# A change to a kernel

A Trainium2 kernel in Tile for eight cores. Each change is traced through the code before it is run; then its result is given, and at the end why.

## The inputs

From the reference program:

~~~python
kernel_name = 'mk_vit_tower_cls_d1_tok_img768_r4_d9675c'
~~~

The reference program's inputs, by name, type and shape, before any split over the cores:

~~~text
x: bfloat16 [128, 3, 64, 64]
cls_tok: bfloat16 [1, 1, 192]
L0_tok_proj_weight: bfloat16 [192, 3, 32, 32]
L0_tok_proj_bias: bfloat16 [192]
L0_tok_pinv: bfloat16 [256, 1024]
L0_attn_w_qkv: bfloat16 [192, 576]
L0_attn_b_qkv: bfloat16 [576]
L0_attn_w_out: bfloat16 [192, 192]
L0_attn_b_out: bfloat16 [192]
L0_ffn_in_weight: bfloat16 [768, 192]
L0_ffn_in_bias: bfloat16 [768]
L0_ffn_out_weight: bfloat16 [768, 192]
~~~

## The kernel

This version passes the check below. Lines that stand in the diff are not repeated here, as marked.

~~~python
import numpy as np
import ml_dtypes
from concourse import bass, mybir
from concourse.libnrt import (
    PhysicalAddress,
    get_dma_mask_from_physical,
    logical_to_physical_core_id,
)
F32 = mybir.dt.float32
BF = mybir.dt.bfloat16
ACTF = mybir.ActivationFunctionType
ALU = mybir.AluOpType
AX = mybir.AxisListType
ENG = mybir.EngineType
def input_shard_spec():
    return {
        "x": (("core_a", "core_b", "hbm"), None, None, None),
# ... lines 18 to 24 stand in the diff
        for par in range(2):
            q = 32 * j + 16 * par
# ... lines 27 to 35 stand in the diff
    out = outs[0]
    x = ins["x"]
    proj, pinv = ins["L0_tok_proj_weight"], ins["L0_tok_pinv"]
    V, S, P_, T = nc.vector, nc.scalar, nc.gpsimd, nc.tensor
    tab = nc.inline_tensor(_tables(), name="ktab")
# ... lines 41 to 49 stand in the diff
        def mmb():
            return pm.tile([128, 1024], BF, name="mm")
        wall = cp.tile([128, 8, 3, 48], BF, name="wall")
        wmine = cp.tile([128, 3, 48], BF, name="wmine")
        fin = [cp.tile([128 if t < 2 else 16, 192], BF, name=f"fin{t}") for t in range(3)]
        allt = [tc.dram_tile([8, 8, 16, 192], BF, name=f"all{t}") for t in range(2)]
        allc = tc.dram_tile([8, 16, 192], BF, name="allc")
        with (
            tc.collective(
                replica_groups=[list(range(8))],
                shared_outs=[wall[:], allt[0][:], allt[1][:], allc[:]],
                sems=3,
            ) as cc,
            tc.manual_schedule(engines=None),
        ):
            s_w, s_0, s_1 = cc.sems
            S.preload_act_table_set("natural_log_exp_and_others")
            pinv_sb = cp.tile([128, 1024], BF, name="pinv_sb")
            proj_sb = cp.tile([72, 2, 1024], BF, name="proj_sb")
            for hh in range(2):
                cs = slice(512 * hh, 512 * hh + 512)
                nc.sync.dma_start(out=pinv_sb[:, cs], in_=pinv[:, cs])
                nc.sync.dma_start(
                    out=proj_sb[:, :, cs],
                    in_=proj[:, :, :, :].rearrange("e c h w -> (e c) (h w)").rearrange("(k p) o -> p k o", k=2)[:, :, cs],
# ... lines 75 to 139 stand in the diff
            def pinv_t(hh):
                pt = mmb()
                for o in range(4):
                    T.transpose(pt[:, 128 * o : 128 * o + 128], pinv_sb[:, 512 * hh + 128 * o : 512 * hh + 128 * o + 128], ident[:])
                V.tensor_copy(out=pinvT[:, 4 * hh : 4 * hh + 4, :], in_=pt[:, 0:512].rearrange("p (o n) -> p o n", o=4))
            def proj_t(o0, n, copy):
                pt = mmb()
                for o in range(n):
                    for k in range(2):
                        T.transpose(
                            pt[:, 144 * o + 72 * k : 144 * o + 72 * k + 72],
                            proj_sb[:, k, 128 * (o0 + o) : 128 * (o0 + o) + 128],
# ... lines 152 to 167 stand in the diff
                base = arm.logical - me
                near, far = [], []
                for r in range(8):
                    ph = logical_to_physical_core_id(base + r, 0, trn_type="TRN2")
                    pa = PhysicalAddress.from_phys(ph)
                    m = get_dma_mask_from_physical(arm.pa.phys, ph)
                    d = bass.Dst(wall[:, me], rid=pa.rid, pnc=pa.pnc, write_sem=s_w.sem)
                    (near if m == 0xFFFF else far).append((m, d))
                fm = far[0][0]
                cc.remote_dma_fused(
                    [
                        bass.RemoteDMATransfer(dma_engine_mask=fm, srcs=[wmine[:]], dsts=[d for _, d in far]),
# ... lines 180 to 202 stand in the diff
                mv = wp.tile([128, 2], F32, name="mv")
                V.bn_aggr(out=mv[0:n], in_=st[0:n])
                return mv
            def ln_rstd(mv, n):
                lt = wp.tile([128, 1], F32, name="lt")
                S.activation(lt[0:n], mv[0:n, 1:2], ACTF.Ln, bias=eps[0:n])
# ... lines 209 to 214 stand in the diff
                    out=z[0:n], in0=src, scalar1=mv[0:n, 0:1], scalar2=rs[0:n, 0:1],
                    op0=ALU.subtract, op1=ALU.mult,
                )
                return z
            def z_transpose(z, n):
                pt = mmb()
                for k in range(2):
                    T.transpose(pt[0:96, n * k : n * k + n], z[0:n, 96 * k : 96 * k + 96], ident[0:n, 0:n])
# ... lines 223 to 319 stand in the diff
                    V.tensor_reduce(out=mx[:, j, :], in_=scj, axis=AX.X, op=ALU.max)
                    T.matmul(
                        scj, lhsT=negid[:], rhs=mx[:, j, :].unsqueeze(2).to_broadcast([128, 8, 17]),
                        start=False, stop=True, skip_group_check=True,
                    )
                    scr = sc[j][:, 0:136].rearrange("p (g r t) -> p g r t", g=4, r=2)
                    S.activation(
                        pr[t][:, :, 32 * j : 32 * j + 32].rearrange("p g (r t) -> p g r t", r=2),
                        scr[:, :, :, t : 16 + t], ACTF.Exp, scale=0.25,
                    )
                    S.activation(pr[t][:, :, 96 + 2 * j : 98 + 2 * j], scr[:, :, :, 16 * (1 - t)], ACTF.Exp, scale=0.25)
            def context(t):
                pt = mmb()
                for g in range(4):
                    T.transpose(pt[:, 128 * g : 128 * g + 128], pr[t][:, g, :], ident[:])
                pT = wp.tile([128, 16, 17], BF, name="pT")
                V.tensor_copy(out=pT[:], in_=pt[:, 0:512].rearrange("p (b r) -> p b r", r=32)[:, :, 0:17])
                sm = mmt()
                T.matmul(sm[0:96, 0:272], lhsT=onesx, rhs=pT[:].rearrange("p b s -> p (b s)"), start=True, stop=True)
                ls = wp.tile([96, 272], F32, name="ls")
                S.activation(ls[:], sm[0:96, 0:272], ACTF.Ln)
                rc = wp.tile([96, 272], F32, name="rc")
                S.activation(rc[:], ls[:], ACTF.Exp, scale=-1.0)
                cx = mmt()
                for h in range(2):
                    T.matmul(
                        cx[0:96, 136 * h : 136 * h + 136],
                        lhsT=vcls[:, 96 * h : 96 * h + 96],
                        rhs=pT[:, 8 * h : 8 * h + 8, :].rearrange("p b s -> p (b s)"),
                        start=h == 0, stop=False, skip_group_check=True,
                    )
                for b8 in range(8):
                    for h in range(2):
                        for j in range(3):
                            T.matmul(
                                cx[32 * j : 32 * j + 32, 136 * h + 17 * b8 : 136 * h + 17 * b8 + 17],
                                lhsT=v2[32 * j : 32 * j + 32, 8 * t + b8, h, :],
                                rhs=pT[32 * j : 32 * j + 32, 8 * h + b8, :],
                                start=False, stop=(b8 == 7 and h == 1), tile_position=(32 * j, 32 * j),
                                skip_group_check=True,
                            )
                V.tensor_tensor(
                    out=ctxT[0:96, :, 136 * t : 136 * t + 136].rearrange("p h (s b) -> p h b s", b=8),
                    in0=cx[0:96, 0:272].rearrange("p (h b s) -> p h b s", h=2, b=8),
# ... lines 364 to 392 stand in the diff
                    hp = mmt()
                    for i in range(3):
                        hc = 3 * g + i
                        for k in range(2):
                            T.matmul(
                                hp[:, n * i : n * i + n],
                                lhsT=w1T[kk(k), k, hc : hc + 763 : 6], rhs=z2T[kk(k), k, o : o + n],
                                start=k == 0, stop=k == 1,
                            )
                    S.activation(
                        gT[:, 3 * g : 3 * g + 3, o : o + n], hp[:, 0 : 3 * n].rearrange("p (i n) -> p i n", i=3), ACTF.Gelu
# ... lines 404 to 413 stand in the diff
                dst = allc[me] if t == 2 else allt[t][me].rearrange("b s e -> s b e")
                ph = logical_to_physical_core_id(base, 0, trn_type="TRN2")
                pa = PhysicalAddress.from_phys(ph)
                cc.remote_dma_fused(
                    [
                        bass.RemoteDMATransfer(
                            dma_engine_mask=get_dma_mask_from_physical(arm.pa.phys, ph),
                            srcs=[fin[t][:]],
                            dsts=[bass.Dst(dst, rid=pa.rid, pnc=pa.pnc, write_sem=sem.sem)],
                        )
                    ]
                )
            TOT = 16 * 4 + 8 * 4
# ... lines 427 to 458 stand in the diff
            norm2(0, mv0, rs0)
            mv1 = outproj(1)
            rs1 = rstd_pool(mv1, 128)
            hidden(0, 128)
            mv2 = outproj(2)
            rs2 = rstd_pool(mv2, 16)
# ... lines 465 to 475 stand in the diff
            for arm in tc.SwitchCoreId([ENG.Pool, ENG.SP, ENG.Activation], n=128):
                send(arm, 1, s_1)
                send(arm, 2, s_1)
                if arm.logical % 8 == 0:
                    cc.wait_inc(s_1, 2 * TOT, acquire=[allt[1][:], allc[:]])
                    store(1, nc.sync, 0, 4)
                    store(1, nc.scalar, 4, 8)
                    nc.sync.dma_start(out=out[:, 0, :].rearrange("(r b) e -> b r e", r=8), in_=allc[:].rearrange("r b e -> b r e"))
~~~

## The check

Each version is built for the chip and then run in the instruction-level simulator with its race detector on. The run must end, and the outputs must be finite and agree with the reference within bounds. A version can fail by a data race, a semaphore race, a deadlock, NaN or inf, wrong values, a read of memory that it has not written, or a refusal by the build. The simulator fills memory that was never written with NaN and refuses most reads of bytes that still belong to an earlier tile. Tile gives a tile its slot at its first write; tiles of one tag take their slots in the order in which the code first writes them, while other ready work may be reordered; a deadlock over slots is found when the kernel is built. The race detector takes semaphore waits and drains, with what follows from them, as order. Queue order serves between TensorE's matmuls and transposes, except in the row-tile case below; on another engine it does not order a compute instruction's write after an earlier compute instruction's read, whatever the distance. It also counts as data races, when nothing orders them, two engines on one PSUM bank and 32-partition quadrant, reads included; two matmuls from different row tiles of one tiling mode into one bank and quadrant; and two Pool instructions in which different Q7 cores both read or both write the same 16 partitions, the cores being counted from each operand's start partition. A wait on an engine's compute instruction covers its earlier compute instructions. Most reads of SBUF or PSUM bytes last written under another tensor's name are refused, padding included.

## Change 1, to the kernel above

~~~diff
--- before.py
+++ after.py
@@ -18,7 +18,7 @@
         "L0_tok_proj_weight": (("core_a", "core_b"), None, None, None),
         "L0_tok_pinv": ("hbm", None),
     }
-TW = 96 + 192 + 2
+TW = 96 + 192 + 384
 def _tables():
     t = np.zeros((128, TW), np.float32)
     for j in range(3):
@@ -27,9 +27,9 @@
             t[q : q + 16, q : q + 16] = 1
             t[96 + 2 * j + par, q : q + 16] = 1
             for h in range(2):
-                c = 96 + 96 * h + q
-                t[96 + 2 * j + par, c : c + 16] = 1
-            t[q : q + 16, 288 + par] = 1
+                c = 96 * h + q
+                t[96 + 2 * j + par, 96 + c : 96 + c + 16] = 1
+                t[:, 288 + 192 * par + c : 288 + 192 * par + c + 16] = 1
     return t.astype(ml_dtypes.bfloat16)
 def kernel(tc, ins, outs):
     nc = tc.nc
@@ -41,9 +41,8 @@
     with (
         tc.sbuf_pool(name="c", bufs=1) as cp,
         tc.sbuf_pool(name="w", bufs=2) as wp,
-        tc.psum_pool(name="pb", bufs=3) as pb,
-        tc.psum_pool(name="ph", bufs=1) as ph_,
-        tc.psum_pool(name="pm", bufs=4) as pm,
+        tc.psum_pool(name="pt", bufs=1) as pt_,
+        tc.psum_pool(name="pm", bufs=5) as pm,
     ):
         def mmt():
             return pm.tile([128, 512], F32, name="mm")
@@ -75,65 +74,78 @@
                 )
             x_sb = cp.tile([128, 3, 512], BF, name="x_sb")
             for ph in range(2):
-                for t in range(2):
-                    nc.sync.dma_start(
-                        out=x_sb[64 * ph + 32 * t : 64 * ph + 32 * t + 32],
-                        in_=x[8 * t : 8 * t + 8, :, :, :]
-                        .rearrange("b c (i g p) w -> g i b c (p w)", i=4, g=2)[ph],
-                    )
+                nc.sync.dma_start(
+                    out=x_sb[64 * ph : 64 * ph + 64],
+                    in_=x[:, :, :, :].rearrange("b c (i g p) w -> g i b c (p w)", i=4, g=2)[ph],
+                )
+            w1_sb = cp.tile([128, 6, 192], BF, name="w1_sb")
+            nc.sync.dma_start(out=w1_sb[:], in_=ins["L0_ffn_in_weight"][:, :].rearrange("(p k) n -> p k n", k=6))
             wqkv = cp.tile([97, 2, 576], BF, name="wqkv")
             nc.sync.dma_start(out=wqkv[0:96], in_=ins["L0_attn_w_qkv"][:, :].rearrange("(k p) n -> p k n", p=96))
-            w1_sb = cp.tile([128, 6, 192], BF, name="w1_sb")
-            nc.sync.dma_start(out=w1_sb[:], in_=ins["L0_ffn_in_weight"][:, :].rearrange("(p k) n -> p k n", k=6))
             wo = cp.tile([97, 2, 192], BF, name="wo")
-            nc.sync.dma_start(out=wo[0:96], in_=ins["L0_attn_w_out"][:, :].rearrange("(k p) n -> p k n", p=96))
             w2 = cp.tile([128, 6, 192], BF, name="w2")
-            nc.sync.dma_start(out=w2[:], in_=ins["L0_ffn_out_weight"][:, :].rearrange("(p k) n -> p k n", k=6))
             w1T = cp.tile([97, 2, 768], BF, name="w1T")
-            warm = cp.tile([128, 512], BF, name="warm")
+            warm = cp.tile([128, 256], BF, name="warm")
             V.memset(warm[:], 0.0)
-            ones = cp.tile([128, 128], BF, name="ones")
-            V.memset(ones[:], 1.0)
             ident = cp.tile([128, 128], BF, name="ident")
             P_.memset(ident[:], 0.0)
             P_.affine_select(
                 out=ident[:], in_=ident[:], compare_op=ALU.not_equal, fill=1.0, base=0,
                 pattern=[[-1, 128]], channel_multiplier=1,
             )
-            cls16 = cp.tile([16, 192], BF, name="cls16")
-            P_.dma_start(out=cls16[:], in_=ins["cls_tok"][0, :, :].to_broadcast([16, 192]))
+            cls = cp.tile([128, 192], BF, name="cls")
+            V.memset(cls[:], 0.0)
+            P_.dma_start(out=cls[0:16, :], in_=ins["cls_tok"][0, :, :].to_broadcast([16, 192]))
             rpb = cp.tile([128, 192], BF, name="rpb")
             V.memset(rpb[:], 0.0)
             P_.dma_start(out=rpb[0:1, :], in_=ins["L0_tok_proj_bias"][:].unsqueeze(0))
             P_.dma_start(out=wqkv[96:97, 1, :], in_=ins["L0_attn_b_qkv"][:].unsqueeze(0))
             ktab = cp.tile([128, TW], BF, name="ktab_sb")
             P_.dma_start(out=ktab[:], in_=tab[:, :])
+            P_.dma_start(out=w1T[96:97, 1, :], in_=ins["L0_ffn_in_bias"][:].unsqueeze(0))
             P_.dma_start(out=wo[96:97, 1, :], in_=ins["L0_attn_b_out"][:].unsqueeze(0))
-            P_.dma_start(out=w1T[96:97, 1, :], in_=ins["L0_ffn_in_bias"][:].unsqueeze(0))
             onesx = ktab[:, 0:96]
             maskv = ktab[96:128, 96:288]
+            mk = ktab[0:97, 288:672].rearrange("p (r n) -> p r n", r=2)
+            nhalf = cp.tile([128, 1], F32, name="nhalf")
+            V.memset(nhalf[:], -0.5)
             eps = cp.tile([128, 1], F32, name="eps")
             V.memset(eps[:], 1e-5)
-            zT = cp.tile([97, 2, 528], BF, name="zT")
+            ones = cp.tile([128, 128], BF, name="ones")
+            V.memset(ones[:], 1.0)
+            zT = cp.tile([97, 2, 640], BF, name="zT")
+            zTc = cp.tile([97, 2, 16], BF, name="zTc")
             ctxT = cp.tile([97, 2, 272], BF, name="ctxT")
             z2T = cp.tile([97, 2, 272], BF, name="z2T")
-            V.memset(zT[96:97, 1, :], 1.0)
+            zgaps = zT[:].rearrange("p k (g n) -> p k g n", n=128)[:, :, 0:5:2]
+            for k in range(2):
+                V.memset(zgaps[:, k], 0.0)
+            V.memset(zT[96:97, 1, 128:256], 1.0)
+            V.memset(zT[96:97, 1, 384:512], 1.0)
+            V.memset(zTc[96:97, 1, :], 1.0)
             V.memset(ctxT[96:97, 1, :], 1.0)
             V.memset(z2T[96:97, 1, :], 1.0)
-            qT = cp.tile([96, 2, 2, 32, 8], BF, name="qT")
+            qT = cp.tile([96, 2, 392], BF, name="qT")
+            kT = cp.tile([96, 2, 2, 34, 8], BF, name="kT")
+            v2 = cp.tile([96, 16, 2, 32], BF, name="v2")
             pr = [cp.tile([128, 4, 128], BF, name=f"pr{t}") for t in range(2)]
             vcls = cp.tile([128, 192], BF, name="vcls")
-            P_.memset(qT[:, :, :, 17:32, :], 0.0)
+            P_.memset(qT[:, :, 272:392], 0.0)
             for t in range(2):
                 P_.memset(pr[t][:, :, 96:128], 0.0)
             P_.memset(vcls[0:96, :], 0.0)
             negid = cp.tile([128, 128], BF, name="negid")
-            P_.tensor_scalar(out=negid[:], in0=ident[:], scalar1=-1.0, scalar2=None, op0=ALU.mult)
-            mask = cp.tile([128, 2], F32, name="mask")
-            wt = ph_.tile([128, 512], F32, name="wt")
+            P_.memset(negid[:], 0.0)
+            P_.affine_select(
+                out=negid[:], in_=negid[:], compare_op=ALU.not_equal, fill=-1.0, base=0,
+                pattern=[[-1, 128]], channel_multiplier=1,
+            )
+            wt = pt_.tile([128, 512], F32, name="wt")
+            tp = [pt_.tile([128, 512], F32, name=f"tp{t}") for t in range(2)]
+            res = [tp[0][:, 0:192], tp[1][:, 0:192], tp[1][0:16, 192:384]]
             def heat(n):
                 for i in range(n):
-                    T.matmul(wt[:, 0:256], lhsT=warm[:, 0:128], rhs=warm[:, 0:256], start=True, stop=True)
+                    T.matmul(wt[:, 0:256], lhsT=warm[:, 0:128], rhs=warm[:], start=True, stop=True)
             heat(10)
             pinvT = cp.tile([128, 8, 128], BF, name="pinvT")
             projT = cp.tile([128, 8, 144], BF, name="projT")
@@ -152,16 +164,22 @@
                             ident[0:72, 0:72],
                         )
                 copy(out=projT[:, o0 : o0 + n, :], in_=pt[:, 0 : 144 * n].rearrange("p (o n) -> p o n", o=n))
-            def fold(o0, n):
-                for o in range(o0, o0 + n):
-                    T.matmul(wps[:, 0:144], lhsT=pinvT[:, o, :], rhs=projT[:, o, :], start=o == 0, stop=o == 7)
             pinv_t(0)
             proj_t(0, 4, S.copy)
             pinv_t(1)
             proj_t(4, 2, V.tensor_copy)
             proj_t(6, 2, S.copy)
+            xo = cp.tile([128, 3, 4, 128], BF, name="xo")
+            def x_order(c, copy):
+                copy(
+                    out=xo[:, c].rearrange("p j (r q) -> p j r q", r=8),
+                    in_=x_sb[:, c, :].rearrange("p (r j q) -> p j r q", r=8, j=4),
+                )
+            x_order(0, V.tensor_copy)
+            x_order(2, S.copy)
             wps = mmt()
-            fold(0, 8)
+            for o in range(8):
+                T.matmul(wps[:, 0:144], lhsT=pinvT[:, o, :], rhs=projT[:, o, :], start=o == 0, stop=o == 7)
             V.tensor_copy(out=wmine[:], in_=wps[:, 0:144].rearrange("p (e c) -> p c e", c=3))
             for arm in tc.SwitchCoreId([ENG.Pool], n=128):
                 me = arm.logical % 8
@@ -180,23 +198,21 @@
                         bass.RemoteDMATransfer(dma_engine_mask=0xFFFF & ~fm, srcs=[wmine[:]], dsts=[d for _, d in near]),
                     ]
                 )
-            xT = cp.tile([128, 3, 512], BF, name="xT")
-            xo = cp.tile([128, 3, 4, 128], BF, name="xo")
-            for c in range(3):
-                xoc = xo[:, c].rearrange("p j (r q) -> p j r q", r=8)
-                xic = x_sb[:, c, :].rearrange("p (r j q) -> p j r q", r=8, j=4)
-                V.tensor_copy(out=xoc, in_=xic)
-            heat(6)
-            for c in range(3):
+            V.memset(wo[0:1, 0, 0:1], 0.0)
+            V.memset(w2[0:1, 0, 0:1], 0.0)
+            nc.sync.dma_start(out=wo[0:96], in_=ins["L0_attn_w_out"][:, :].rearrange("(k p) n -> p k n", p=96))
+            nc.sync.dma_start(out=w2[:], in_=ins["L0_ffn_out_weight"][:, :].rearrange("(p k) n -> p k n", k=6))
+            xT = cp.tile([128, 3, 2, 256], BF, name="xT")
+            x_order(1, V.tensor_copy)
+            heat(4)
+            for c in (0, 2, 1):
                 pt = mmb()
                 for j in range(4):
                     T.transpose(pt[:, 128 * j : 128 * j + 128], xo[:, c, j, :], ident[:])
-                src = pt[:, 0:512].rearrange("p (j g b) -> p j g b", j=4, b=8)
-                dst = xT[:, c, :].rearrange("p (g j b) -> p j g b", j=4, b=8)
-                if c == 1:
-                    V.tensor_copy(out=dst, in_=src)
-                else:
-                    S.copy(out=dst, in_=src)
+                src = pt[:, 0:512].rearrange("p (j g t b) -> p t j g b", j=4, t=2, b=8)
+                for t in range(2):
+                    dst = xT[:, c, t, :].rearrange("p (g j b) -> p j g b", j=4, b=8)
+                    (S.copy if c == 2 else V.tensor_copy)(out=dst, in_=src[:, t])
             def ln_stats(src, n):
                 st = wp.tile([128, 6], F32, name="st")
                 V.bn_stats(out=st[0:n], in_=src)
@@ -209,6 +225,12 @@
                 rs = wp.tile([128, 1], F32, name="rs")
                 S.activation(rs[0:n], lt[0:n], ACTF.Exp, scale=-0.5)
                 return rs
+            def rstd_pool(mv, n):
+                rs = wp.tile([128, 1], F32, name="rs")
+                ve = wp.tile([128, 1], F32, name="lt")
+                V.tensor_scalar(out=ve[0:n], in0=mv[0:n, 1:2], scalar1=1e-5, scalar2=None, op0=ALU.add)
+                P_.tensor_tensor(out=rs[0:n], in0=ve[0:n], in1=nhalf[0:n], op=ALU.pow)
+                return rs
             def ln_apply(src, mv, rs, n):
                 z = wp.tile([128, 192], BF, name="z")
                 V.tensor_scalar(
@@ -223,97 +245,114 @@
                 return pt[0:96, 0 : 2 * n].rearrange("p (k n) -> p k n", k=2)
             def kk(k):
                 return slice(0, 97) if k else slice(0, 96)
-            mv = ln_stats(cls16[:], 16)
+            mv = ln_stats(cls[0:16], 16)
             rs = ln_rstd(mv, 16)
-            zc = ln_apply(cls16[:], mv, rs, 16)
-            V.tensor_copy(out=mask[:], in_=ktab[:, 288:290])
-            def cls_vals():
-                V.tensor_copy(out=zT[0:96, :, 256:272], in_=z_transpose(zc, 16))
+            zc = ln_apply(cls[0:16], mv, rs, 16)
+            wkm = cp.tile([97, 2, 2, 192], BF, name="wkm")
+            for k in range(2):
+                P_.tensor_tensor(
+                    out=wkm[kk(k), k], in0=wqkv[kk(k), k, 192:384].unsqueeze(1).to_broadcast([97 if k else 96, 2, 192]),
+                    in1=mk[kk(k)], op=ALU.mult,
+                )
+            def w1_transpose(k, copy):
+                pt = mmb()
+                for h in range(6):
+                    T.transpose(pt[0:96, 128 * h : 128 * h + 128], w1_sb[:, h, 96 * k : 96 * k + 96], ident[:])
+                copy(
+                    out=w1T[0:96, k, :].rearrange("p (n h) -> p h n", h=6),
+                    in_=pt[0:96, 0:768].rearrange("p (h n) -> p h n", h=6),
+                )
+            w1_transpose(0, S.copy)
+            heat(3)
+            cc.wait_inc(s_w, 64, acquire=[wall[:]])
+            def tokens(t):
+                T.matmul(res[t], lhsT=ones[:], rhs=rpb[:], start=True, stop=False, skip_group_check=True)
+                for ck in range(6):
+                    c, ph = ck // 2, ck % 2
+                    T.matmul(
+                        res[t].rearrange("p (a e) -> p a e", a=4),
+                        lhsT=xT[:, c, t, 128 * ph : 128 * ph + 128],
+                        rhs=wall[:].rearrange("p (a h) c e -> p a h c e", h=2)[:, :, ph, c, :],
+                        start=False, stop=ck == 5, skip_group_check=True,
+                    )
+            def cls_rows():
+                T.matmul(res[2], lhsT=ident[:, 0:16], rhs=cls[:], start=False, stop=True, skip_group_check=True)
+                V.tensor_copy(out=zTc[0:96], in_=z_transpose(zc, 16))
+                cp_ = mmt()
+                for g in range(6):
+                    for k in range(2):
+                        w = wqkv[kk(k), k, 96 * g : 96 * g + 96] if g < 2 else wkm[kk(k), k, g % 2, 96 * (g // 2 - 1) : 96 * (g // 2)]
+                        T.matmul(cp_[0:96, 16 * g : 16 * g + 16], lhsT=w, rhs=zTc[kk(k), k, :], start=k == 0, stop=k == 1)
                 vcp = mmt()
                 for k in range(2):
                     T.matmul(
                         vcp[96:128, 0:192],
-                        lhsT=zT[kk(k), k, 256:257].to_broadcast([97 if k else 96, 32]),
+                        lhsT=zTc[kk(k), k, 0:1].to_broadcast([97 if k else 96, 32]),
                         rhs=wqkv[kk(k), k, 384:576],
                         start=k == 0, stop=k == 1, tile_position=(0, 96),
                     )
+                V.tensor_copy(out=qT[:, :, 128:144], in_=cp_[0:96, 0:32].rearrange("p (h n) -> p h n", h=2))
+                V.tensor_copy(
+                    out=kT[:, :, :, 16:18, :].rearrange("p h r s b -> p (h r) (s b)"),
+                    in_=cp_[0:96, 32:96].rearrange("p (g n) -> p g n", g=4),
+                )
                 V.tensor_tensor(out=vcls[96:128, :], in0=vcp[96:128, 0:192], in1=maskv, op=ALU.mult)
-            def w1_transpose(k):
-                pt = mmb()
-                for h in range(6):
-                    T.transpose(pt[0:96, 128 * h : 128 * h + 128], w1_sb[:, h, 96 * k : 96 * k + 96], ident[:])
-                S.copy(
-                    out=w1T[0:96, k, :].rearrange("p (n h) -> p h n", h=6),
-                    in_=pt[0:96, 0:768].rearrange("p (h n) -> p h n", h=6),
-                )
-            cc.wait_inc(s_w, 64, acquire=[wall[:]])
-            h1 = [cp.tile([128, 192], F32, name=f"h1_{t}") for t in range(2)]
-            kT = cp.tile([96, 2, 2, 2, 17, 8], BF, name="kT")
-            v2 = cp.tile([96, 16, 2, 32], BF, name="v2")
-            def tokens(t):
-                tp = mmt()
-                T.matmul(tp[:, 0:192], lhsT=ones[:, 0:128], rhs=rpb[:], start=True, stop=False)
-                for ck in range(6):
-                    c, ph = ck // 2, ck % 2
-                    T.matmul(
-                        tp[:, 0:192].rearrange("p (a e) -> p a e", a=4),
-                        lhsT=xT[:, c, 256 * ph + 128 * t : 256 * ph + 128 * t + 128],
-                        rhs=wall[:].rearrange("p (a h) c e -> p a h c e", h=2)[:, :, ph, c, :],
-                        start=False, stop=ck == 5,
-                    )
-                return tp
             def z_store(t, z):
-                ztv = z_transpose(z, 128)
-                V.tensor_copy(out=zT[0:96, :, 128 + 144 * t : 256 + 144 * t], in_=ztv)
-                S.copy(out=zT[0:96, :, 400 * t : 400 * t + 128], in_=ztv)
+                V.tensor_copy(out=zT[0:96, :, 128 + 256 * t : 256 + 256 * t], in_=z_transpose(z, 128))
             def qk(t):
-                rhs = lambda k: zT[kk(k), k, 128 + 136 * t : 264 + 136 * t]
-                def proj_to(p, o, c0):
+                sl = slice(18, 34) if t else slice(0, 16)
+                def to(p, o, w):
                     for k in range(2):
-                        T.matmul(p[0:96, o : o + 136], lhsT=wqkv[kk(k), k, c0 : c0 + 96], rhs=rhs(k), start=k == 0, stop=k == 1)
-                qp, k0, k1 = mmt(), mmt(), mmt()
+                        T.matmul(
+                            p[0:96, o : o + 128], lhsT=w(k), rhs=zT[kk(k), k, 128 + 256 * t : 256 + 256 * t],
+                            start=k == 0, stop=k == 1,
+                        )
+                kps = []
                 for h in range(2):
-                    proj_to(qp, 136 * h, 96 * h)
-                proj_to(k0, 0, 192)
-                proj_to(k1, 0, 288)
-                S.copy(out=qT[:, :, t, 0:17, :], in_=qp[0:96, 0:272].rearrange("p (h s b) -> p h s b", h=2, b=8))
-                for h, kp in ((0, k0), (1, k1)):
+                    kp = mmt()
                     for par in range(2):
-                        dst, src = kT[:, h, t, par, :, :], kp[0:96, 0:136].rearrange("p (s b) -> p s b", b=8)
-                        if h:
-                            S.mul(out=dst, in_=src, mul=mask[0:96, par : par + 1])
-                        else:
-                            V.tensor_scalar(out=dst, in0=src, scalar1=mask[0:96, par : par + 1], scalar2=None, op0=ALU.mult)
+                        to(kp, 128 * par, lambda k: wkm[kk(k), k, par, 96 * h : 96 * h + 96])
+                    kps.append(kp)
+                qp = mmt()
+                for h in range(2):
+                    to(qp, 128 * h, lambda k: wqkv[kk(k), k, 96 * h : 96 * h + 96])
+                for h in range(2):
+                    (S.copy if h else V.tensor_copy)(
+                        out=kT[:, h, :, sl, :], in_=kps[h][0:96, 0:256].rearrange("p (r s b) -> p r s b", r=2, b=8)
+                    )
+                S.copy(out=qT[:, :, 8 * sl.start : 8 * sl.stop], in_=qp[0:96, 0:256].rearrange("p (h n) -> p h n", h=2))
             def vals(t):
                 vp = mmt()
+                wv = lambda k, j, par: wqkv[kk(k), k, 384:576].rearrange("p (h j r d) -> p j r h d", h=2, j=3, r=2)[:, j, par]
+                ov = vp[:].rearrange("p (b h r d) -> p b r h d", b=8, h=2, r=2)
                 for b8 in range(8):
-                    for k in range(2):
-                        for j in range(3):
-                            T.matmul(
-                                vp[32 * j : 32 * j + 32, 64 * b8 : 64 * b8 + 64].rearrange("p (h n) -> p h n", h=2),
-                                lhsT=zT[kk(k), k, 272 * t + b8 : 272 * t + 249 + b8 : 8],
-                                rhs=wqkv[kk(k), k, 384:576].rearrange("p (h n) -> p h n", h=2)[:, :, 32 * j : 32 * j + 32],
-                                start=k == 0, stop=k == 1,
-                                tile_position=(0, 32 * j),
-                            )
-                for par in range(2):
-                    src = vp[0:96, :].rearrange("p (b h r d) -> p r (b h) d", b=8, h=2, r=2)[:, par]
-                    dst = v2[:, 8 * t : 8 * t + 8, :, 16 * par : 16 * par + 16].rearrange("p b h d -> p (b h) d")
-                    S.mul(out=dst, in_=src, mul=mask[0:96, par : par + 1])
-            def softmax(t):
-                sc = [pb.tile([128, 512], F32, name="sc") for j in range(3)]
+                    for par in range(2):
+                        o = 256 * t + (0 if par else 128) + b8
+                        for k in range(2):
+                            for j in range(3):
+                                T.matmul(
+                                    ov[32 * j : 32 * j + 32, b8, par],
+                                    lhsT=zT[kk(k), k, o : o + 249 : 8], rhs=wv(k, j, par),
+                                    start=k == 0, stop=k == 1, tile_position=(0, 32 * j),
+                                )
+                S.copy(out=v2[:, 8 * t : 8 * t + 8, :, :].rearrange("p b h n -> p (b h n)"), in_=vp[0:96, :])
+            def scores(t):
+                sc = [mmt() for j in range(3)]
                 for g in range(4):
                     h, s = g // 2, g % 2
                     for c in range(4):
+                        o = 136 * t + 4 * s + c
                         for j in range(3):
                             T.matmul(
                                 sc[j][32 * c : 32 * c + 32, 34 * g : 34 * g + 34].rearrange("p (r t) -> p r t", r=2),
-                                lhsT=qT[32 * j : 32 * j + 32, h, t, :, 4 * s + c],
-                                rhs=kT[32 * j : 32 * j + 32, h, t, :, :, 4 * s + c],
+                                lhsT=qT[32 * j : 32 * j + 32, h, o : o + 249 : 8],
+                                rhs=kT[32 * j : 32 * j + 32, h, :, 17 * t : 17 * t + 17, 4 * s + c],
                                 start=g == 0, stop=False,
                                 tile_position=(32 * j, 32 * c),
                                 skip_group_check=True,
                             )
+                return sc
+            def softmax(t, sc):
                 mx = wp.tile([128, 3, 8], BF, name="mx")
                 for j in range(3):
                     scj = sc[j][:, 0:136].rearrange("p (g t) -> p g t", t=17)
@@ -364,29 +403,18 @@
                     in1=rc[:].rearrange("p (h b s) -> p h b s", h=2, b=8),
                     op=ALU.mult,
                 )
-            h2 = [cp.tile([128, 192], F32, name=f"h2_{t}") for t in range(3)]
             def nn(t):
                 return 128 if t < 2 else 16
             def outproj(t):
                 n = nn(t)
-                ap = mmt()
                 o = (0, 144, 128)[t]
                 for k in range(2):
-                    T.matmul(ap[0:n, 0:192], lhsT=ctxT[kk(k), k, o : o + n], rhs=wo[kk(k), k, :], start=k == 0, stop=k == 1)
-                V.tensor_tensor(out=h2[t][0:n], in0=ap[0:n, 0:192], in1=(h1[t][:] if t < 2 else cls16[:]), op=ALU.add)
-                return ln_stats(h2[t][0:n], n)
+                    T.matmul(res[t], lhsT=ctxT[kk(k), k, o : o + n], rhs=wo[kk(k), k, :], start=False, stop=k == 1, skip_group_check=True)
+                return ln_stats(res[t], n)
             def norm2(t, mv, rs):
                 n = nn(t)
-                z = ln_apply(h2[t][0:n], mv, rs, n)
+                z = ln_apply(res[t], mv, rs, n)
                 V.tensor_copy(out=z2T[0:96, :, 128 * t : 128 * t + n], in_=z_transpose(z, n))
-            nhalf = cp.tile([128, 1], F32, name="nhalf")
-            P_.memset(nhalf[:], -0.5)
-            def rstd_pool(mv, n):
-                ve = wp.tile([128, 1], F32, name="lt")
-                V.tensor_scalar(out=ve[0:n], in0=mv[0:n, 1:2], scalar1=1e-5, scalar2=None, op0=ALU.add)
-                rs = wp.tile([128, 1], F32, name="rs")
-                P_.tensor_tensor(out=rs[0:n], in0=ve[0:n], in1=nhalf[0:n], op=ALU.pow)
-                return rs
             gT = cp.tile([128, 6, 272], BF, name="gT")
             def hidden(o, n):
                 for g in range(2):
@@ -404,10 +432,9 @@
                     )
             def final(t):
                 n = nn(t)
-                fp = mmt()
                 for hc in range(6):
-                    T.matmul(fp[0:n, 0:192], lhsT=gT[:, hc, 128 * t : 128 * t + n], rhs=w2[:, hc, :], start=hc == 0, stop=hc == 5)
-                V.tensor_tensor(out=fin[t][0:n], in0=fp[0:n, 0:192], in1=h2[t][0:n], op=ALU.add)
+                    T.matmul(res[t], lhsT=gT[:, hc, 128 * t : 128 * t + n], rhs=w2[:, hc, :], start=False, stop=hc == 5, skip_group_check=True)
+                V.tensor_copy(out=fin[t][0:n], in_=res[t])
             def send(arm, t, sem):
                 me = arm.logical % 8
                 base = arm.logical - me
@@ -427,32 +454,32 @@
             outv = out[:, 1:17, :].rearrange("(r t b) s e -> t r b (s e)", r=8, t=2)
             def store(t, eng, r0, r1):
                 eng.dma_start(out=outv[t, r0:r1], in_=allt[t][r0:r1].rearrange("r b s e -> r b (s e)"))
-            tps = [tokens(0), tokens(1)]
-            cls_vals()
-            heat(6)
+            tokens(0)
+            tokens(1)
             mvs, rss = [None, None], [None, None]
-            mvs[0] = ln_stats(tps[0][:, 0:192], 128)
+            mvs[0] = ln_stats(res[0], 128)
             rss[0] = ln_rstd(mvs[0], 128)
-            mvs[1] = ln_stats(tps[1][:, 0:192], 128)
-            z0 = ln_apply(tps[0][:, 0:192], mvs[0], rss[0], 128)
+            cls_rows()
+            heat(4)
+            mvs[1] = ln_stats(res[1], 128)
+            z0 = ln_apply(res[0], mvs[0], rss[0], 128)
             rss[1] = ln_rstd(mvs[1], 128)
-            S.copy(out=h1[0][:], in_=tps[0][:, 0:192])
             z_store(0, z0)
             heat(2)
-            z1 = ln_apply(tps[1][:, 0:192], mvs[1], rss[1], 128)
+            z1 = ln_apply(res[1], mvs[1], rss[1], 128)
             qk(0)
-            S.copy(out=h1[1][:], in_=tps[1][:, 0:192])
             z_store(1, z1)
             vals(0)
-            softmax(0)
+            sc0 = scores(0)
             qk(1)
+            softmax(0, sc0)
             vals(1)
             context(0)
-            softmax(1)
-            w1_transpose(0)
+            sc1 = scores(1)
+            softmax(1, sc1)
             mv0 = outproj(0)
             rs0 = ln_rstd(mv0, 128)
-            w1_transpose(1)
+            w1_transpose(1, S.copy)
             heat(4)
             context(1)
             S.preload_act_table_set("gelu_and_others")
@@ -465,11 +492,12 @@
             norm2(1, mv1, rs1)
             norm2(2, mv2, rs2)
             final(0)
-            for arm in tc.SwitchCoreId([ENG.Pool, ENG.SP], n=128):
+            for arm in tc.SwitchCoreId([ENG.Pool, ENG.SP, ENG.Activation], n=128):
                 send(arm, 0, s_0)
                 if arm.logical % 8 == 0:
                     cc.wait_inc(s_0, TOT, acquire=[allt[0][:]])
-                    store(0, nc.sync, 0, 8)
+                    store(0, nc.sync, 0, 4)
+                    store(0, nc.sync, 4, 8)
             hidden(128, 144)
             final(1)
             final(2)
~~~

### Trace

1. The diff, hunk by hunk.
 - Table: `TW` goes from 98+192 columns to 672; two 192-wide parity masks start at column 288.
 - PSUM: `pb`, `ph`, `pm` (3+1+4) become `pt` (wt, tp0, tp1) and `pm` with 5.
 - Loads: `x_sb` takes two DMAs instead of four; `wo` and `w2` load later, behind a small memset.
 - `cls` is a zero-filled 128-row tile. `zT` becomes 640 wide with zero gaps; `zTc`, `wkm`, `nhalf` are added or moved.
 - `qT` becomes `[96, 2, 392]`, `kT` becomes `[96, 2, 2, 34, 8]`. `negid` is built by select.
 - `xo`/`xT` are reordered; `xT` is indexed by t.
 - `res[t]` keeps the residual in PSUM; `h1`, `h2` go.
 - `cls_rows`, `qk`, `vals`, `scores`, `softmax` are rewritten and the main sequence is reordered: `scores(0)` precedes `qk(1)`.
 - The last store of t=0 is split in two on `nc.sync`.

2. PSUM space. `wt`, `tp0`, `tp1` take 3 banks; tag `mm` takes 5 slots of 2 KiB, as 512 F32 and 1024 BF are both 2048 bytes. 3+5=8 banks, exactly the total.

3. Image layout. An `x_sb` partition is now 64·ph+16·i+8·t+b. After transpose, pt column 128j + 64ph+16i+8t+b is read through `"p (j g t b) -> p t j g b"` with g=(ph,i) of 8. It lands at xT[:, c, t, 32g+8j+b], which is 128ph+32i+8j+b. `tokens` reads `xT[:, c, t, 128 * ph : 128 * ph + 128]`: the 128 rows (i j b) of that half. This agrees. `x_order` runs for c=0, 2, 1, all before the transposes.

4. Residual in PSUM. Does a later group lose the first one's bits? `tokens(1)` starts with `start=True` into tp1 columns 0:192 over all four quadrants. The Trainium skill's page on PSUM says this clears the bits of the whole bank on those quadrants. `cls_rows` then writes `res[2]` (tp1, rows 0:16, columns 192:384) with `start=False`: the bits there are clear, so it overwrites. Nothing later on tp0 or tp1 uses `start=True`; `outproj` and `final` add. `ident[:, 0:16]` against `cls` gives the 16 class rows, and rows 16:128 of `cls` are zeroed. DVE reads between matmuls are of the same tile, so Tile orders them by bank. Closed.

5. Masks and class rows. `wkm[.., par, 192]` is wqkv columns 192:384 times `mk`, where mask par holds ones at 96h+32j+16par. In `cls_rows`, g=2..5 select (par, h) = (0,0),(1,0),(0,1),(1,1); the destination `(h r)` order of kT matches. `zTc[96:97, 1]` is memset to 1, and k=0 uses only rows 0:96. The Pool operands are all in SBUF. Closed.

6. Slots of tag `mm` around `qk(1)`. `sc0 = scores(0)` holds 3 slots until `softmax(0)`, which comes after `qk(1)`. `qk(1)` writes kp0 and kp1, making 5 live, then qp as a sixth. Is this a cycle? The copy of kp0 on Vector depends only on kp0's matmuls, not on qp, and no earlier Vector instruction waits on qp. It can run while TensorE holds at qp; it frees kp0's slot and qp proceeds. Nothing printed closes a cycle. `context` holds pt, sm, cx in turn, then `scores(1)` needs three more; cx is released by a product that does not depend on `scores(1)`.

7. `vals`: for t=0, par=1, o runs 0..7 and the slice `o : o + 249 : 8` ends at 255: gap 0:128, then tokens 128:256. For par=0, o=128+b8 reaches 383, which is tokens 0 then gap 256:384. For t=1 the ends are 511 and 639. The gaps are zeroed by `zgaps` (groups 0, 2, 4) on all 97 rows, and row 96 is 1 in the token ranges. Every byte is written before its read. Outputs for j use separate quadrants, and each (b8, par) pair of k finishes before the next start on that quadrant. Closed.

8. `scores` and the query columns. The left operand is `qT[32 * j : 32 * j + 32, h, o : o + 249 : 8]` with `o = 136 * t + 4 * s + c`. The writers of qT are:
 - `P_.memset(qT[:, :, 272:392], 0.0)`: columns 272..391;
 - `cls_rows`: `qT[:, :, 128:144]`;
 - `qk(t)`: `8 * sl.start : 8 * sl.stop`, which is 0:128 for t=0 and 144:272 for t=1.
 All omitted lines stand in the diff, so these are all.
 First trip, t=0, s=0, c=0: o=0, columns 0, 8, …, 248, 32 of them. Entries 0..15 are tokens of half 0, entry 16 is column 128 (class), entry 17 is column 136 (class of half 1). Entries 18..31 are columns 144..248. A middle trip, s=0, c=3: columns 3..251. Last trip, s=1, c=3: columns 7..255, of which 151..255 lie in 144:272.

9. Who has written columns 144:256 by then? The sequence is `qk(0)`, `z_store(1, z1)`, `vals(0)`, `sc0 = scores(0)`, `qk(1)`. Only `qk(1)` writes 144:272, and its copy stands after `scores(0)`. Could the copy be moved ahead? It overwrites bytes that `scores(0)` reads, so Tile records it as a write after that read and keeps the read first. Before the change `P_.memset(qT[:, :, :, 17:32, :], 0.0)` covered the padding rows of both halves; the new memset covers only the padding that t=1 needs. `qT` is a single tile in a pool of one buffer, so no earlier iteration filled it.
 The read therefore meets bytes never written. As weights, entries 18..31 become output rows 18..31 of each 32-row quadrant of `sc[j]`: padding rows, yet still read by `scj` (`sc[j][:, 0:136]`) and exponentiated.

10. Same question for t=1. o goes from 136 to 143 and the columns end at 391. Columns 136:144 are class, 144:272 come from `qk(1)`, 272:392 are the memset. `scores(1)` is sound. For kT, t=0 reads s 0..16 and t=1 reads 17..33, all written by `qk` and `cls_rows`.

11. Remaining places. The memsets of `wo[0:1, 0, 0:1]` and `w2[0:1, 0, 0:1]` precede DMAs that overwrite them, which Tile orders. The two stores of t=0 both follow `cc.wait_inc(s_0, TOT, ...)`. `negid` selects -1 on the diagonal over a zeroed tile.

12. Weighing. The only fault found is on every schedule: the first matmul of `scores(0)` reads qT columns 144..248 before `qk(1)` writes them. The simulator fills such bytes with NaN, so NaN in the scores would be its consequence; the cause met first is the read of unwritten SBUF. The PSUM accumulation and the slot sum of step 6 are the next riskiest and appear to hold. The forecast is a failure by a read of memory never written.

Verdict before the run: it reads memory that it has not written, or goes out of bounds (chance of passing: 4 in 100).

### Result

The version read memory that it had not written, or went out of bounds.

~~~text
concourse.bass_interp.WorkerFailure: Worker process crashed during simulation: 1 (exit code 1), 2 (exit code 1), 3 (exit code 1), 4 (exit code 1), 5 (exit code 1), 6 (exit code 1), 7 (exit code 1), 8 (exit code 1)
Worker 1 raised RuntimeError: Attempt to read data for sbuf tensor qT_173 (id: 31) accessed memory that's partially uninitialized
(The other workers' errors are in this exception's `raised`, and on stderr.)
~~~

## Trying a fix

Steps 8 and 9 found it: the message's partially uninitialized `qT_173` is `qT`, whose columns 144 to 255 `scores(0)` reads before `qk(1)` writes them. Zeros can stand there first. Widening the memset keeps `scores(0)` ahead; every other printed read is covered.

~~~diff
--- before.py
+++ after.py
@@ -131,5 +131,5 @@
             pr = [cp.tile([128, 4, 128], BF, name=f"pr{t}") for t in range(2)]
             vcls = cp.tile([128, 192], BF, name="vcls")
-            P_.memset(qT[:, :, 272:392], 0.0)
+            P_.memset(qT[:, :, 144:392], 0.0)
             for t in range(2):
                 P_.memset(pr[t][:, :, 96:128], 0.0)
~~~

Columns 144:392 are zeroed before `scores(0)`. Tile then keeps the copy of `qk(1)` into 144:272 after both the memset and that read. Rows 18 to 31 get zero scores, and `context` takes only rows 0 to 16. No tile or PSUM slot is added, and the failing version already built. What remains is a race or wrong value that the crash hid, chiefly in the residual kept in PSUM; the flags and layouts traced agree, so a pass is likely. Chance of passing: 88 in 100.

The patched version passed the check.

The run confirms that no read of unwritten bytes remains and that the reordered stages agree with the reference; it was not run on a chip. The patch cures the fault: the padding read by `scores(0)` holds zeros. It gives up nothing of the change, only widening one memset. The copy of `qk(1)` into `qT` still has to follow the reads of `scores(0)`, as in the change. No hunk was tested alone.

## Why change 1 failed

The rule comes from the check: every byte that a matmul reads must have been written, whether or not its result is used later. Before the change each t had its own 32 entries in `qT`, and `P_.memset(qT[:, :, :, 17:32, :], 0.0)` filled the padding of both, so the place of `qk(1)` did not matter to the reads for t=0.

On a chip (not run) the unwritten columns feed only query rows that `context` drops, but those rows pass through the `negid` matmul, where a leftover NaN could spread to other rows; harm depends on the leftover bytes.

The trace in hindsight. The forecast was right, and by the real cause. Steps 8 and 9 decided it: the column ranges of the `qT` writers set against the strided read, then the place of `qk(1)` after `scores(0)`. The patched version keeps the residual in PSUM (step 4), the five `mm` slots around `qk(1)` (step 6) and the `zT` gaps (step 7), so its pass bears out those readings in the simulator. Step 6 had closed its doubt with "Nothing printed closes a cycle"; the failing version had already been built, which is where a deadlock over slots would have been found.

To carry over. When a strided operand's padding is made to overlap another stage's output range, list each writer's columns and check, for each read, that every column it takes, discarded rows included, is written before that read in code order.
